# A change to a kernel

A Trainium2 kernel in raw Bass. Each change is traced through the code before it is run; then its result is given, and at the end why.

## The inputs

From the reference program:

~~~python
kernel_name = 'mk_conv_preact_d1_conv_nchw256_54c41c'
_drawn_inputs = setup_inputs
def setup_inputs(seed: int = 0):
    np.random.seed(seed)
    _w = jnp.asarray
    def _rec_inputs():
        import jax
        import jax.numpy as jnp
        _gk = jax.random.key(seed)
        x = -0.0003957 + 1 * jax.random.normal(jax.random.fold_in(_gk, 1), (64, 256, 28, 28), jnp.float32)
        return x
    x = _rec_inputs()
    def _L0_conv_setup():
        import jax, jax.numpy as jnp
        import numpy as np
        from jax import lax
        K = 8
        SCALE = 100.0
        @jax.custom_vjp
        def bin_w(x):
            return jnp.sign(x)
        def _bin_w_fwd(x):
            return (jnp.sign(x), None)
        def _bin_w_bwd(_, g):
            return (g,)
        bin_w.defvjp(_bin_w_fwd, _bin_w_bwd)
        @jax.custom_vjp
        def bin_a(x):
            return jnp.sign(x)
        def _bin_a_fwd(x):
            return (jnp.sign(x), x)
        def _bin_a_bwd(x, g):
            return (g * jnp.clip(2.0 - jnp.abs(2.0 * x), 0.0, None),)
        bin_a.defvjp(_bin_a_fwd, _bin_a_bwd)
        @jax.custom_vjp
        def sdp(m, z, rv):
            return (rv @ z)[0] + m
        def _sdp_fwd(m, z, rv):
            return ((rv @ z)[0] + m, rv)
        def _sdp_bwd(rv, g):
            grad_m = g
            grad_z = rv.T @ g[None, :] * np.sqrt(SCALE)
            return (grad_m, grad_z, jnp.zeros_like(rv))
        sdp.defvjp(_sdp_fwd, _sdp_bwd)
        def _forward(x, M, Z, alpha, rv):
            N = M.size
            m = M.reshape(N)
            z = Z.reshape(K, N)
            A = m * m + jnp.sum(z * z, axis=0) / SCALE
            inv = lax.rsqrt(A)
            m_used = m + lax.stop_gradient(m * inv - m)
            z_used = z + lax.stop_gradient(z * inv - z)
            w = sdp(m_used, z_used, rv)
            bw = bin_w(w).reshape(M.shape)
            ba = bin_a(x)
            out = lax.conv_general_dilated(ba, bw, window_strides=(1, 1), padding=((1, 1), (1, 1)), dimension_numbers=('NCHW', 'OIHW', 'NCHW'))
            return out * alpha
        key = jax.random.key(seed)
        k1, k2, k3, k4, k5 = jax.random.split(key, 5)
        x = jax.random.normal(k1, (64, 256, 28, 28), dtype=jnp.float32)
        M = jax.random.normal(k2, (256, 256, 3, 3), dtype=jnp.float32)
        Z = jax.random.normal(k3, (8, 256, 256, 3, 3), dtype=jnp.float32)
        alpha = jax.random.uniform(k4, (256, 1, 1), dtype=jnp.float32)
        rv = jax.random.normal(k5, (1, 8), dtype=jnp.float32) * np.float32(1.0 / np.sqrt(SCALE))
        return {'x': x, 'M': M, 'Z': Z, 'alpha': alpha, 'rv': rv}
    _L0_conv_all = _L0_conv_setup()
    _L0_conv_in = {k: v for k, v in _L0_conv_all.items() if k in ('M', 'Z', 'alpha', 'rv', )}
    del _L0_conv_all
    return {
        "x": x,
        "L0_conv_M": _L0_conv_in["M"],
        "L0_conv_Z": _L0_conv_in["Z"],
        "L0_conv_alpha": _L0_conv_in["alpha"],
        "L0_conv_rv": _L0_conv_in["rv"],
    }
def setup_inputs(seed=0):
    import zlib
    import numpy as np
    out = dict(_drawn_inputs(seed))
    spreads = {}
    factors = {}
    for name, (base, spread) in spreads.items():
        noise = np.random.default_rng([zlib.crc32(name.encode()), seed]).standard_normal(out[name].shape)
        drawn = base * np.exp(spread * noise) if base else spread * noise
        out[name] = jnp.asarray(drawn.astype(out[name].dtype))
    for name, factor in factors.items():
        out[name] = (out[name] * factor).astype(out[name].dtype)
    return out
~~~

## The kernel

This version passes the check below. Lines that stand in the diff are not repeated here, as marked.

~~~python
from contextlib import ExitStack
import concourse.bass as bass
from concourse import mybir
P = 128
ALU = mybir.AluOpType
ACT = mybir.ActivationFunctionType
BF16 = mybir.dt.bfloat16
F32 = mybir.dt.float32
GROUPS = 32
GN_EPS = 1e-5
Z_SCALE = 100.0
BODY = 8
LOAD_LEAD = 6
STAT_LEAD = 4
# ... lines 15 to 20 stand in the diff
    K, CO, CI, KH, KW = Z.shape
    HALVES = C // P
    assert HALVES == 2 and CO == C and CI == C and N % BODY == 0 and KH == 3 and KW == 3
    PIX = H * W
    TR = H // 2
# ... lines 26 to 37 stand in the diff
    out_v = out.rearrange("n (h p) a b -> n p h (a b)", p=P)
    z_v = Z.rearrange("k o i a b -> o k (i a b)")
    m_v = M.rearrange("o i a b -> o (i a b)")
    alpha_v = alpha.rearrange("(h p) a b -> h p (a b)", p=P)
    with ExitStack() as ctx:
        def sb(name, shape, dt):
            return ctx.enter_context(nc.sbuf_tensor(name, shape, dt))
        def psum(name, shape, dt):
            return ctx.enter_context(nc.psum_tensor(name, shape, dt))
        def sem(name):
            return ctx.enter_context(nc.semaphore(name))
        x_sb = sb("x_sb", [P, BODY, HALVES, PIX], F32)
# ... lines 50 to 64 stand in the diff
        alpha_sb = sb("alpha_sb", [P, HALVES], F32)
# ... lines 66 to 71 stand in the diff
        bn = sb("bn", [P, 2, 2, 6], F32)
        chan = sb("chan", [P, SMALL, 4], F32)
        grp = sb("grp", [P, SMALL, 4], F32)
# ... lines 75 to 81 stand in the diff
        odd_part = sb("odd_part", [P, 2, HALF_PIX], F32)
        even_ps = [psum(f"even_ps{i}", [P, 512], F32) for i in range(4)]
        odd_ps = [psum(f"odd_ps{i}", [P, 512], F32) for i in range(2)]
# ... lines 85 to 91 stand in the diff
        borders_zero = sem("borders_zero")
# ... lines 93 to 116 stand in the diff
        m2_done = sem("m2_done")
        m3_done = sem("m3_done")
        m0_done = sem("m0_done")
        m1_copied = sem("m1_copied")
        diff_done = sem("diff_done")
        odd_part_done = sem("odd_part_done")
        odd_out = sem("odd_out")
        even_out = sem("even_out")
        def need(eng, s, value):
            if not (isinstance(value, int) and value <= 0):
                eng.wait_ge(s, value)
        def rows_of(slot, h, parity):
            return x_sb[:, slot, h, :].rearrange("p (t r w) -> p t r w", r=2, w=W)[:, :, parity, :]
        block = ctx.enter_context(nc.Block())
        @block.sync
        def _(sp):
            sp.dma_start(rv_sb[:], rv.to_broadcast([P, K])).then_inc(consts_loaded, 16)
            for h in range(HALVES):
# ... lines 135 to 144 stand in the diff
                sp.dma_start(x_sb[:, s], x_v[i0 + s]).then_inc(x_loaded[s], 16)
            def store(i0, s):
                sp.wait_ge(odd_out, (i0 + s + 1) * HALVES)
                sp.wait_ge(even_out, (i0 + s + 1) * HALVES)
# ... lines 149 to 157 stand in the diff
                    store(i0, s)
                    t = s + LOAD_LEAD
                    if t < BODY:
                        load(i0, t, first)
                    elif not last:
                        load(i0 + BODY, t - BODY, False)
            body(0, True, False)
            with sp.Fori(BODY, N - 2 * BODY + 1, BODY) as i0:
                body(i0, False, False)
            body(N - BODY, False, True)
            for s in range(BODY):
# ... lines 169 to 185 stand in the diff
                need(pe, grp_copied, i)
                pe.matmul(grp_ps[:, 0:2], avg_sums[:], chan[:, k % SMALL, 0:2], start=True, stop=True)
                pe.matmul(grp_ps[:, 2:4], avg_means[:], chan[:, k % SMALL, 2:4], start=True, stop=True).then_inc(grp_done, 1)
            def product(bank, point, row0, step, s, h, start, stop):
                for ch in range(HALVES):
                    for kw in range(KW):
                        e = points[:, s % SMALL, ch, row0:row0 + step * (TR - 1) + 1:step, kw:kw + W]
                        mm = pe.matmul(bank[:, 0:HALF_PIX], u[:, ch, point, kw, h * P:(h + 1) * P], e,
                                       start=start and ch == 0 and kw == 0,
                                       stop=stop and ch == HALVES - 1 and kw == KW - 1, skip_group_check=True)
                return mm
            def finish(t, k):
                s, h = divmod(k, HALVES)
                need(pe, odd_out, t - 1)
# ... lines 200 to 210 stand in the diff
                    i, t = i0 + s, i0 * HALVES + k
                    if h == 0:
                        pe.wait_ge(points_done, (i + 1) * 3)
                    need(pe, even_out, t - 3)
                    product(even_ps[k % 4], 1, E12, 1, s, h, True, False).then_inc(m1_done, 1)
                    if not (first and k == 0):
                        finish(t - 1, (k - 1) % (BODY * HALVES))
                    pe.wait_ge(m1_copied, t + 1)
                    product(even_ps[k % 4], 2, E12 + TR, 1, s, h, False, False).then_inc(m2_done, 1)
                    if h == 0 and not (last and s + GROUP_LEAD >= BODY):
                        group(i + GROUP_LEAD, s + GROUP_LEAD)
            body(0, True, False)
            with pe.Fori(BODY, N - 2 * BODY + 1, BODY) as i0:
                body(i0, False, False)
            body(N - BODY, False, True)
            finish(TILES - 1, BODY * HALVES - 1)
# ... lines 227 to 253 stand in the diff
            def sums(i0, s):
                act.wait_ge(x_loaded[s], (i0 + BODY) * 2)
                need(act, act_sums_done, (i0 + s) * 2)
                nc.scalar.activation(unread[:, 0], x_sb[:, s, 0], ACT.Copy,
                                     accum_out=chan[:, s % SMALL, 0:1]).then_inc(act_sums_done, 1)
                nc.scalar.activation(unread[:, 1], x_sb[:, s, 0], ACT.Square,
                                     accum_out=chan[:, s % SMALL, 1:2]).then_inc(act_sums_done, 1)
            def copy_group(i, s):
                act.wait_ge(grp_done, i + 1)
# ... lines 263 to 296 stand in the diff
                    if s + ahead < BODY or not last:
                        f(i0 + s + ahead, (s + ahead) % BODY)
                for k in range(BODY * HALVES):
                    s, h = divmod(k, HALVES)
                    t = i0 * HALVES + k
                    act.wait_ge(m1_done, t + 1)
                    need(act, diff_done, t - 1)
                    nc.scalar.activation(m1_two[:, k % 2], even_ps[k % 4][:, 0:HALF_PIX], ACT.Copy,
                                         scale=alpha_two[:, h:h + 1]).then_inc(m1_copied, 1)
                    if h == 0:
                        lead(deviation, s, SIGN_LEAD)
                        if s + STAT_LEAD < BODY:
                            sums(i0, s + STAT_LEAD)
                        elif not last:
                            sums(i0 + BODY, s + STAT_LEAD - BODY)
                    else:
                        lead(copy_group, s, GROUP_LEAD)
                        lead(image_signs, s, SIGN_LEAD)
            body(0, True, False)
            with act.Fori(BODY, N - 2 * BODY + 1, BODY) as i0:
                body(i0, False, False)
            body(N - BODY, False, True)
        @block.gpsimd
        def _(pool):
            made = [0]
            def after(ins):
                made[0] += 1
                ins.then_inc(const_step, 1)
                pool.wait_ge(const_step, made[0])
# ... lines 326 to 331 stand in the diff
                after(nc.gpsimd.affine_select(out=v, in_=v, compare_op=ALU.is_ge, fill=0.0, base=0,
                                              pattern=[[-CPG, P // CPG], [0, CPG]], channel_multiplier=1))
                after(nc.gpsimd.affine_select(out=v, in_=v, compare_op=ALU.is_ge, fill=0.0, base=CPG - 1,
                                              pattern=[[CPG, P // CPG], [0, CPG]], channel_multiplier=-1))
            nc.gpsimd.memset(signs[:], 0.0).then_inc(borders_zero, 1)
            steps = [0]
            def then(ins):
# ... lines 339 to 365 stand in the diff
                n = i * 2 + steps[0]
                mean = grp[:, k, 0:4:2]
                nc.gpsimd.tensor_tensor(mean_sq[:, k], mean, mean, ALU.mult).then_inc(pool_step, 1)
                pool.wait_ge(pool_step, n + 1)
                nc.gpsimd.tensor_tensor(var[:, k], grp[:, k, 1:4:2], mean_sq[:, k], ALU.subtract).then_inc(pool_step, 1)
                pool.wait_ge(pool_step, n + 2)
                if between:
                    between()
                nc.gpsimd.tensor_scalar(var_eps[:, k], var[:, k], 0.0, GN_EPS, ALU.max, ALU.add).then_inc(var_done, 1)
            def odd(t, k):
                s, h = divmod(k, HALVES)
                v = odd_part[:, k % 2].rearrange("p (a b) -> p a b", b=W)
                pool.wait_ge(diff_done, t + 1)
                nc.gpsimd.tensor_tensor(v, v, rows_of(s, h, 1), ALU.add).then_inc(odd_part_done, 1)
            for s in range(GROUP_LEAD):
                variance(s, s)
            def body(i0, first, last):
                for k in range(BODY * HALVES):
                    s, h = divmod(k, HALVES)
                    def odd_before():
                        if not (first and k == 0):
                            odd(i0 * HALVES + k - 1, (k - 1) % (BODY * HALVES))
                    if h == 1 and (s + GROUP_LEAD < BODY or not last):
                        variance(i0 + s + GROUP_LEAD, (s + GROUP_LEAD) % BODY, odd_before)
                    else:
                        odd_before()
            body(0, True, False)
            with pool.Fori(BODY, N - 2 * BODY + 1, BODY) as i0:
                body(i0, False, False)
            body(N - BODY, False, True)
            odd(TILES - 1, BODY * HALVES - 1)
        @block.vector
        def _(dve):
            steps = [0]
            def then(ins):
                steps[0] += 1
                ins.then_inc(dve_step, 1)
                dve.wait_ge(dve_step, steps[0])
            dve.wait_ge(consts_loaded, 16 * (1 + HALVES))
# ... lines 405 to 440 stand in the diff
                if first_output:
                    first_output()
                nc.vector.bn_aggr(chan[:, k, 2:4], bn[:, b].rearrange("p c k -> p (c k)")).then_inc(dve_step, 1)
                dve.wait_ge(dve_step, n + 3)
                if second_output:
                    second_output()
# ... lines 447 to 460 stand in the diff
                sg = signs[:, s % 2]
                pt = points[:, s % SMALL]
                nc.vector.tensor_tensor(pt[:, :, 0:H].rearrange("p h a b -> p h (a b)"), sg[:, :, 0:H * PW],
                                        sg[:, :, 2 * PW:(H + 2) * PW], ALU.subtract).then_inc(points_done, 1)
                pairs = sg[:, :, PW:(H + 1) * PW].rearrange("p h (t r b) -> p h t r b", r=2, b=PW)
                r1, r2 = pairs[:, :, :, 0], pairs[:, :, :, 1]
                nc.vector.tensor_tensor(pt[:, :, E12:E12 + TR], r1, r2, ALU.add).then_inc(points_done, 1)
                nc.vector.tensor_tensor(pt[:, :, E12 + TR:PROWS], r2, r1, ALU.subtract).then_inc(points_done, 1)
            def diff(t, k):
                h = k % HALVES
                dve.wait_ge(m2_done, t + 1)
                dve.wait_ge(m1_copied, t + 1)
                nc.vector.scalar_tensor_tensor(out=odd_part[:, k % 2], in0=even_ps[k % 4][:, 0:HALF_PIX],
                                               scalar=alpha_neg[:, h:h + 1], in1=m1_two[:, k % 2],
                                               op0=ALU.mult, op1=ALU.add).then_inc(diff_done, 1)
            def odd_output(t, k):
                s, h = divmod(k, HALVES)
                dve.wait_ge(m3_done, t + 1)
                dve.wait_ge(odd_part_done, t + 1)
                nc.vector.scalar_tensor_tensor(
                    out=rows_of(s, h, 1), in0=odd_ps[k % 2][:, 0:HALF_PIX].rearrange("p (a b) -> p a b", b=W),
                    scalar=alpha_sb[:, h:h + 1], in1=odd_part[:, k % 2].rearrange("p (a b) -> p a b", b=W),
                    op0=ALU.mult, op1=ALU.add).then_inc(odd_out, 1)
            def even_output(t, k):
                s, h = divmod(k, HALVES)
                dve.wait_ge(m0_done, t + 1)
                nc.vector.scalar_tensor_tensor(
# ... lines 488 to 498 stand in the diff
                    s, h = divmod(k, HALVES)
                    t = i0 * HALVES + k
                    if not (first and k == 0):
                        diff(t - 1, (k - 1) % (BODY * HALVES))
                    if h == 0:
# ... lines 504 to 510 stand in the diff
                        sums(i, (s + STAT_LEAD) % BODY, lambda: odd_output(*before), lambda: even_output(*before))
                    elif not (first and k == 0):
                        odd_output(*before)
                        even_output(*before)
            body(0, True, False)
            with dve.Fori(BODY, N - 2 * BODY + 1, BODY) as i0:
                body(i0, False, False)
            body(N - BODY, False, True)
            diff(TILES - 1, BODY * HALVES - 1)
            odd_output(TILES - 1, BODY * HALVES - 1)
            even_output(TILES - 1, BODY * HALVES - 1)
_INS = ['x', 'L0_conv_M', 'L0_conv_Z', 'L0_conv_alpha', 'L0_conv_rv']
def kernel(**inputs):
    import numpy as _np
    import concourse.bacc as _bacc
    from concourse import mybir as _mybir
    from concourse.bass_utils import run_bass_kernel_spmd as _run
    nc = _bacc.Bacc("TRN2", target_bir_lowering=False, num_devices=1)
    arrays, args = {}, []
    for name in _INS:
        a = _np.ascontiguousarray(inputs[name])
        arrays[f"in_{name}_dram"] = a
        args.append(nc.dram_tensor(f"in_{name}_dram", a.shape, _mybir.dt.from_np(a.dtype), kind="ExternalInput").ap())
    args.append(nc.dram_tensor("out_0_dram", inputs["x"].shape, _mybir.dt.float32, kind="ExternalOutput").ap())
    conv_preact(nc, *args)
    r = _run(nc, [arrays], core_ids=[0])
    return r.results[0]["out_0_dram"]
~~~

## The check

Each version is built for the chip and then run in the instruction-level simulator with its race detector on. The run must end, and the outputs must be finite and agree with the reference within bounds. A version can fail by a data race, a semaphore race, a deadlock, NaN or inf, wrong values, a read of memory that it has not written, or a refusal by the build. The simulator fills memory that was never written with NaN and refuses most reads of bytes that still belong to an earlier tile. The race detector takes semaphore waits and drains, with what follows from them, as order. Queue order serves between TensorE's matmuls and transposes, except in the row-tile case below; on another engine it does not order a compute instruction's write after an earlier compute instruction's read, whatever the distance. It also counts as data races, when nothing orders them, two engines on one PSUM bank and 32-partition quadrant, reads included; two matmuls from different row tiles of one tiling mode into one bank and quadrant; and two Pool instructions in which different Q7 cores both read or both write the same 16 partitions, the cores being counted from each operand's start partition. A wait on an engine's compute instruction covers its earlier compute instructions. Most reads of SBUF or PSUM bytes last written under another tensor's name are refused, padding included.

## Change 1, to the kernel above

~~~diff
--- before.py
+++ after.py
@@ -15,6 +15,9 @@
 GROUP_LEAD = 3
 SIGN_LEAD = 2
 POINT_LEAD = 1
+ZR = 4
+SQ = 2
+QR = 4
 SMALL = 4
 def conv_preact(nc, x, M, Z, alpha, rv, out):
     N, C, H, W = x.shape
@@ -26,12 +29,16 @@
     HALF_PIX = TR * W
     PH, PW = H + 2, W + 2
     TAPS = KH * KW
-    CB = 64
+    CB = 32
     CHUNKS_PER_HALF = CI // CB
     CHUNKS = HALVES * CHUNKS_PER_HALF
     CW = CB * TAPS
     CPG = C // GROUPS
     TILES = N * HALVES
+    PARTS = CHUNKS_PER_HALF // HALVES
+    INV_LAG = 1
+    SIGN_LAG = 3
+    CONST_STEPS = 14
     E12 = H
     PROWS = H + 2 * TR
     x_v = x.rearrange("n (h p) a b -> n p h (a b)", p=P)
@@ -50,15 +57,13 @@
         signs = sb("signs", [P, 2, HALVES, PH * PW], BF16)
         points = sb("points", [P, SMALL, HALVES, PROWS, PW], BF16)
         u = sb("u", [P, HALVES, 4, KW, CO], BF16)
-        z_sb = sb("z_sb", [P, 2, K, CW], F32)
-        m_sb = sb("m_sb", [P, 2, CW], F32)
-        z_sq = sb("z_sq", [P, K, CW], F32)
-        m_sq = sb("m_sq", [P, 2, CW], F32)
-        a_sum = sb("a_sum", [P, 2, CW], F32)
-        root = sb("root", [P, 2, CW], F32)
-        inv = sb("inv", [P, CW], F32)
-        q = sb("q", [P, 2, CW], F32)
-        w_sign = sb("w_sign", [P, 2, 2 * CW], BF16)
+        z_sb = sb("z_sb", [P, ZR, K, CW], F32)
+        m_sb = sb("m_sb", [P, ZR, CW], F32)
+        z_sq = sb("z_sq", [P, SQ, K, CW], F32)
+        m_sq = sb("m_sq", [P, SQ, CW], F32)
+        inv = sb("inv", [P, QR, CW], F32)
+        q = sb("q", [P, QR, CW], F32)
+        w_sign = sb("w_sign", [P, 2, PARTS * CW], BF16)
         g_half = sb("g_half", [P, 2, KH, P], BF16)
         g_sum = sb("g_sum", [P, 2, P], BF16)
         rv_sb = sb("rv_sb", [P, K], F32)
@@ -66,6 +71,8 @@
         alpha_neg = sb("alpha_neg", [P, HALVES], F32)
         alpha_two = sb("alpha_two", [P, HALVES], F32)
         ident = sb("ident", [P, P], BF16)
+        one = sb("one", [P, P], F32)
+        hundredth = sb("hundredth", [P, P], F32)
         avg_sums = sb("avg_sums", [P, P], F32)
         avg_means = sb("avg_means", [P, P], F32)
         unread = sb("unread", [P, 2, PIX], BF16)
@@ -75,7 +82,6 @@
         mean_sq = sb("mean_sq", [P, SMALL, 2], F32)
         var = sb("var", [P, SMALL, 2], F32)
         var_eps = sb("var_eps", [P, SMALL, 2], F32)
-        std = sb("std", [P, SMALL, 2], F32)
         rstd = sb("rstd", [P, SMALL, 2], F32)
         shift = sb("shift", [P, SMALL, 2], F32)
         m1_two = sb("m1_two", [P, 2, HALF_PIX], F32)
@@ -85,7 +91,7 @@
         grp_ps = psum("grp_ps", [P, 512], F32)
         wt_ps = psum("wt_ps", [P, 1024], BF16)
         consts_loaded = sem("consts_loaded")
-        z_loaded = [sem(f"z_loaded{i}") for i in range(2)]
+        z_loaded = [sem(f"z_loaded{i}") for i in range(ZR)]
         x_loaded = [sem(f"x_loaded{i}") for i in range(BODY)]
         stored = [sem(f"stored{i}") for i in range(BODY)]
         const_step = sem("const_step")
@@ -93,24 +99,25 @@
         alpha_ready = sem("alpha_ready")
         pool_step = sem("pool_step")
         dve_step = sem("dve_step")
-        squares_done = sem("squares_done")
-        sq_sum_done = sem("sq_sum_done")
+        z_squares_done = sem("z_squares_done")
+        m_squares_done = sem("m_squares_done")
+        fold_done = sem("fold_done")
         q_done = sem("q_done")
         a_done = sem("a_done")
-        root_done = sem("root_done")
+        inv_done = sem("inv_done")
         w_done = sem("w_done")
         w_sign_done = sem("w_sign_done")
         wt_done = sem("wt_done")
         g_done = sem("g_done")
+        g_half_done = sem("g_half_done")
         u_done = sem("u_done")
         act_sums_done = sem("act_sums_done")
         dve_sums_done = sem("dve_sums_done")
         grp_done = sem("grp_done")
         grp_copied = sem("grp_copied")
         var_done = sem("var_done")
-        std_done = sem("std_done")
-        rstd_step = sem("rstd_step")
         rstd_done = sem("rstd_done")
+        shift_done = sem("shift_done")
         signs_done = sem("signs_done")
         points_done = sem("points_done")
         m1_done = sem("m1_done")
@@ -135,10 +142,11 @@
                 sp.dma_start(alpha_sb[:, h:h + 1], alpha_v[h]).then_inc(consts_loaded, 16)
             def load_chunk(c):
                 h, b = divmod(c, CHUNKS_PER_HALF)
-                need(sp, q_done, c - 1)
-                need(sp, squares_done, 2 * (c - 1))
-                sp.dma_start(z_sb[:, c % 2], z_v[h * P:(h + 1) * P, :, b * CW:(b + 1) * CW]).then_inc(z_loaded[c % 2], 16)
-                sp.dma_start(m_sb[:, c % 2], m_v[h * P:(h + 1) * P, b * CW:(b + 1) * CW]).then_inc(z_loaded[c % 2], 16)
+                need(sp, q_done, c - ZR + 1)
+                need(sp, z_squares_done, c - ZR + 1)
+                need(sp, m_squares_done, c - ZR + 1)
+                sp.dma_start(z_sb[:, c % ZR], z_v[h * P:(h + 1) * P, :, b * CW:(b + 1) * CW]).then_inc(z_loaded[c % ZR], 16)
+                sp.dma_start(m_sb[:, c % ZR], m_v[h * P:(h + 1) * P, b * CW:(b + 1) * CW]).then_inc(z_loaded[c % ZR], 16)
             def load(i0, s, first):
                 if not first:
                     sp.wait_ge(stored[s], i0 * 2)
@@ -149,9 +157,9 @@
                 sp.dma_start(out_v[i0 + s], x_sb[:, s]).then_inc(stored[s], 16)
             for c in range(CHUNKS):
                 load_chunk(c)
-                if c >= CHUNKS - STAT_LEAD:
-                    load(0, c - (CHUNKS - STAT_LEAD), True)
-            for s in range(STAT_LEAD, LOAD_LEAD):
+                if c in (CHUNKS - 5, CHUNKS - 3):
+                    load(0, (c - (CHUNKS - 5)) // 2, True)
+            for s in range(2, LOAD_LEAD):
                 load(0, s, True)
             def body(i0, first, last):
                 for s in range(BODY):
@@ -169,17 +177,23 @@
                 sp.wait_ge(stored[s], 16 * (N // BODY))
         @block.tensor
         def _(pe):
-            def transpose_weights():
-                pe.wait_ge(const_step, 8)
-                for g in range(HALVES * HALVES):
-                    pe.wait_ge(w_sign_done, 2 * (g + 1))
-                    v = w_sign[:, g % 2].rearrange("p (i a b) -> p a b i", a=KH, b=KW)
-                    for kw in range(KW):
-                        r = g * KW + kw
-                        need(pe, g_done, 3 * r)
-                        for kh in range(KH):
-                            mm = pe.transpose(wt_ps[:, kh * P:(kh + 1) * P], v[:, kh, kw, :], ident[:])
-                        mm.then_inc(wt_done, 1)
+            def chunk_a(c):
+                pe.wait_ge(fold_done, c + 1)
+                need(pe, inv_done, c - 3)
+                for k in range(K // 2):
+                    pe.matmul(even_ps[c % 4][:, 0:CW], hundredth[:], z_sq[:, c % SQ, k], start=k == 0, stop=False)
+                pe.wait_ge(m_squares_done, c + 1)
+                pe.matmul(even_ps[c % 4][:, 0:CW], one[:], m_sq[:, c % SQ], start=False, stop=True).then_inc(a_done, 1)
+            def transpose_weights(g):
+                pe.wait_ge(w_sign_done, PARTS * (g + 1))
+                v = w_sign[:, g % 2].rearrange("p (i a b) -> p a b i", a=KH, b=KW)
+                for kw in range(KW):
+                    r = g * KW + kw
+                    need(pe, g_done, 2 * r)
+                    need(pe, g_half_done, r)
+                    for kh in range(KH):
+                        mm = pe.transpose(wt_ps[:, kh * P:(kh + 1) * P], v[:, kh, kw, :], ident[:])
+                    mm.then_inc(wt_done, 1)
             def group(i, k):
                 pe.wait_ge(act_sums_done, 2 * (i + 1))
                 pe.wait_ge(dve_sums_done, i + 1)
@@ -200,11 +214,18 @@
                 product(odd_ps[k % 2], 3, 1, 2, s, h, True, True).then_inc(m3_done, 1)
                 pe.wait_ge(diff_done, t + 1)
                 product(even_ps[k % 4], 0, 0, 2, s, h, False, True).then_inc(m0_done, 1)
-            transpose_weights()
-            for i in range(GROUP_LEAD):
+            pe.wait_ge(const_step, CONST_STEPS)
+            for c in range(CHUNKS + SIGN_LAG):
+                if c < CHUNKS:
+                    chunk_a(c)
+                if c >= SIGN_LAG and c % PARTS == SIGN_LAG - 1 and c >= PARTS + SIGN_LAG - 1:
+                    transpose_weights((c - SIGN_LAG + 1) // PARTS - 1)
+                if c == CHUNKS - 1:
+                    group(0, 0)
+            for i in range(1, GROUP_LEAD):
                 group(i, i)
             pe.wait_ge(u_done, 2 * HALVES * HALVES * KW)
-            pe.wait_ge(g_done, 3 * HALVES * HALVES * KW)
+            pe.wait_ge(g_done, 2 * HALVES * HALVES * KW)
             def body(i0, first, last):
                 for k in range(BODY * HALVES):
                     s, h = divmod(k, HALVES)
@@ -227,27 +248,24 @@
         @block.scalar
         def _(act):
             def chunk_squares(c):
-                act.wait_ge(z_loaded[c % 2], 32 * (c // 2 + 1))
-                need(act, a_done, c)
-                nc.scalar.activation(z_sq[:], z_sb[:, c % 2], ACT.Square).then_inc(squares_done, 1)
-                nc.scalar.activation(m_sq[:, c % 2], m_sb[:, c % 2], ACT.Square).then_inc(squares_done, 1)
-            def chunk_root(c):
+                act.wait_ge(z_loaded[c % ZR], 32 * (c // ZR + 1))
+                need(act, a_done, c - SQ + 1)
+                nc.scalar.activation(z_sq[:, c % SQ], z_sb[:, c % ZR], ACT.Square).then_inc(z_squares_done, 1)
+            def chunk_inv(c):
                 act.wait_ge(a_done, c + 1)
-                need(act, w_done, c - 1)
-                nc.scalar.activation(root[:, c % 2], a_sum[:, c % 2], ACT.Sqrt).then_inc(root_done, 1)
+                need(act, w_done, c - QR + 1)
+                nc.scalar.activation(inv[:, c % QR], even_ps[c % 4][:, 0:CW],
+                                     ACT.Abs_reciprocal_sqrt).then_inc(inv_done, 1)
             def chunk_sign(c):
                 act.wait_ge(w_done, c + 1)
-                g = c // 2
+                g, part = divmod(c, PARTS)
                 need(act, wt_done, KW * (g - 1))
-                nc.scalar.activation(w_sign[:, g % 2, (c % 2) * CW:(c % 2 + 1) * CW], q[:, c % 2],
+                nc.scalar.activation(w_sign[:, g % 2, part * CW:(part + 1) * CW], q[:, c % QR],
                                      ACT.Sign).then_inc(w_sign_done, 1)
             def copy_taps(r):
                 g, kw = divmod(r, KW)
                 h, ch = divmod(g, HALVES)
-                act.wait_ge(wt_done, r + 1)
-                need(act, u_done, 2 * (r - 1))
-                nc.scalar.activation(g_half[:, r % 2], wt_ps[:, 0:KH * P].rearrange("p (a o) -> p a o", o=P),
-                                     ACT.Copy, scale=0.5).then_inc(g_done, 1)
+                act.wait_ge(g_half_done, r + 1)
                 nc.scalar.activation(u[:, ch, 0, kw, h * P:(h + 1) * P], wt_ps[:, 0:P], ACT.Copy).then_inc(g_done, 1)
                 nc.scalar.activation(u[:, ch, 3, kw, h * P:(h + 1) * P], wt_ps[:, 2 * P:3 * P],
                                      ACT.Copy, scale=-1.0).then_inc(g_done, 1)
@@ -263,34 +281,40 @@
                 nc.scalar.activation(grp[:, s % SMALL], grp_ps[:, 0:4], ACT.Copy).then_inc(grp_copied, 1)
             def deviation(i, s):
                 act.wait_ge(var_done, i + 1)
-                nc.scalar.activation(std[:, s % SMALL], var_eps[:, s % SMALL], ACT.Sqrt).then_inc(std_done, 1)
+                nc.scalar.activation(rstd[:, s % SMALL], var_eps[:, s % SMALL],
+                                     ACT.Abs_reciprocal_sqrt).then_inc(rstd_done, 1)
             def image_signs(i, s):
-                act.wait_ge(rstd_done, i + 1)
+                act.wait_ge(shift_done, i + 1)
                 need(act, points_done, 3 * (i - 1))
                 for h in range(HALVES):
                     o = signs[:, s % 2, h].rearrange("p (a b) -> p a b", b=PW)[:, 1:H + 1, 1:W + 1]
                     nc.scalar.activation(o, x_sb[:, s, h].rearrange("p (a b) -> p a b", b=W), ACT.Sign,
                                          bias=shift[:, s % SMALL, h:h + 1],
                                          scale=rstd[:, s % SMALL, h:h + 1]).then_inc(signs_done, 1)
-            for c in range(CHUNKS + 2):
+            for c in range(CHUNKS + SIGN_LAG):
                 if c < CHUNKS:
                     chunk_squares(c)
-                if 1 <= c <= CHUNKS:
-                    chunk_root(c - 1)
-                if c >= 2:
-                    chunk_sign(c - 2)
-                    if c % 2 == 1:
+                if INV_LAG <= c < CHUNKS + INV_LAG:
+                    chunk_inv(c - INV_LAG)
+                if c >= SIGN_LAG:
+                    chunk_sign(c - SIGN_LAG)
+                    if c % PARTS == SIGN_LAG - 1:
                         for kw in range(KW):
-                            copy_taps((c - 3) // 2 * KW + kw)
-            for s in range(STAT_LEAD):
+                            copy_taps(((c - SIGN_LAG + 1) // PARTS - 1) * KW + kw)
+                if c == CHUNKS - 2:
+                    sums(0, 0)
+                if c == CHUNKS - 1:
+                    sums(0, 1)
+            copy_group(0, 0)
+            deviation(0, 0)
+            act.wait_ge(borders_zero, 1)
+            image_signs(0, 0)
+            for s in range(2, STAT_LEAD):
                 sums(0, s)
-            for s in range(GROUP_LEAD):
+            for s in range(1, GROUP_LEAD):
                 copy_group(s, s)
-            for s in range(SIGN_LEAD):
-                deviation(s, s)
-            act.wait_ge(borders_zero, 1)
-            for s in range(SIGN_LEAD):
-                image_signs(s, s)
+            deviation(1, 1)
+            image_signs(1, 1)
             act.wait_ge(alpha_ready, 2)
             def body(i0, first, last):
                 def lead(f, s, ahead, groups=False):
@@ -326,6 +350,10 @@
             after(nc.gpsimd.memset(ident[:], 0.0))
             after(nc.gpsimd.affine_select(out=ident[:], in_=ident[:], compare_op=ALU.not_equal, fill=1.0, base=0,
                                           pattern=[[-1, P]], channel_multiplier=1))
+            for diag, value in ((one, 1.0), (hundredth, 1.0 / Z_SCALE)):
+                after(nc.gpsimd.memset(diag[:], 0.0))
+                after(nc.gpsimd.affine_select(out=diag[:], in_=diag[:], compare_op=ALU.not_equal, fill=value, base=0,
+                                              pattern=[[-1, P]], channel_multiplier=1))
             for avg, value in ((avg_sums, 1.0 / (CPG * PIX)), (avg_means, 1.0 / CPG)):
                 v = avg[:].rearrange("p (g c) -> p g c", c=CPG)
                 after(nc.gpsimd.memset(avg[:], value))
@@ -339,27 +367,28 @@
                 steps[0] += 1
                 ins.then_inc(pool_step, 1)
                 pool.wait_ge(pool_step, steps[0])
-            def chunk_sum(c):
-                pool.wait_ge(squares_done, 2 * (c + 1))
-                k = K // 2
-                while k > 1:
-                    then(nc.gpsimd.tensor_tensor(z_sq[:, 0:k], z_sq[:, 0:k], z_sq[:, k:2 * k], ALU.add))
-                    k //= 2
-                nc.gpsimd.tensor_tensor(z_sq[:, 0], z_sq[:, 0], z_sq[:, 1], ALU.add).then_inc(sq_sum_done, 1)
+            def chunk_fold(c):
+                pool.wait_ge(z_loaded[c % ZR], 32 * (c // ZR + 1))
+                need(pool, a_done, c - SQ + 1)
+                nc.gpsimd.tensor_tensor(m_sq[:, c % SQ], m_sb[:, c % ZR], m_sb[:, c % ZR],
+                                        ALU.mult).then_inc(m_squares_done, 1)
+                pool.wait_ge(z_squares_done, c + 1)
+                nc.gpsimd.tensor_tensor(z_sq[:, c % SQ, 0:K // 2], z_sq[:, c % SQ, 0:K // 2],
+                                        z_sq[:, c % SQ, K // 2:K], ALU.add).then_inc(fold_done, 1)
             def combine_taps(r):
                 g, kw = divmod(r, KW)
                 h, ch = divmod(g, HALVES)
-                pool.wait_ge(g_done, 3 * r + 1)
+                pool.wait_ge(g_half_done, r + 1)
                 then(nc.gpsimd.tensor_tensor(g_sum[:, r % 2], g_half[:, r % 2, 0], g_half[:, r % 2, 2], ALU.add))
                 for point, op in ((1, ALU.add), (2, ALU.subtract)):
                     nc.gpsimd.tensor_tensor(u[:, ch, point, kw, h * P:(h + 1) * P], g_sum[:, r % 2],
                                             g_half[:, r % 2, 1], op).then_inc(u_done, 1)
-            for c in range(CHUNKS + 3):
+            for c in range(CHUNKS + SIGN_LAG):
                 if c < CHUNKS:
-                    chunk_sum(c)
-                if c >= 3 and c % 2 == 1:
+                    chunk_fold(c)
+                if c >= SIGN_LAG and c % PARTS == SIGN_LAG - 1:
                     for kw in range(KW):
-                        combine_taps((c - 3) // 2 * KW + kw)
+                        combine_taps(((c - SIGN_LAG + 1) // PARTS - 1) * KW + kw)
             def variance(i, s, between=None):
                 pool.wait_ge(grp_copied, i + 1)
                 k = s % SMALL
@@ -405,36 +434,28 @@
             nc.vector.tensor_scalar(alpha_neg[:], alpha_sb[:], -1.0, None, ALU.mult).then_inc(alpha_ready, 1)
             nc.vector.tensor_scalar(alpha_two[:], alpha_sb[:], 2.0, None, ALU.mult).then_inc(alpha_ready, 1)
             def chunk_q(c):
-                dve.wait_ge(z_loaded[c % 2], 32 * (c // 2 + 1))
-                need(dve, w_sign_done, c - 1)
+                dve.wait_ge(z_loaded[c % ZR], 32 * (c // ZR + 1))
+                need(dve, w_sign_done, c - QR + 1)
                 for k in range(K):
                     ins = nc.vector.scalar_tensor_tensor(
-                        out=q[:, c % 2], in0=z_sb[:, c % 2, k], scalar=rv_sb[:, k:k + 1],
-                        in1=m_sb[:, c % 2] if k == 0 else q[:, c % 2], op0=ALU.mult, op1=ALU.add)
+                        out=q[:, c % QR], in0=z_sb[:, c % ZR, k], scalar=rv_sb[:, k:k + 1],
+                        in1=m_sb[:, c % ZR] if k == 0 else q[:, c % QR], op0=ALU.mult, op1=ALU.add)
                     if k < K - 1:
                         then(ins)
                 ins.then_inc(q_done, 1)
-            def chunk_a(c):
-                dve.wait_ge(sq_sum_done, c + 1)
-                need(dve, root_done, c - 1)
-                nc.vector.scalar_tensor_tensor(out=a_sum[:, c % 2], in0=z_sq[:, 0], scalar=1.0 / Z_SCALE,
-                                               in1=m_sq[:, c % 2], op0=ALU.mult, op1=ALU.add).then_inc(a_done, 1)
             def chunk_w(c):
-                dve.wait_ge(root_done, c + 1)
-                then(nc.vector.reciprocal(inv[:], root[:, c % 2]))
+                dve.wait_ge(inv_done, c + 1)
                 dve.wait_ge(q_done, c + 1)
-                nc.vector.tensor_tensor(q[:, c % 2], q[:, c % 2], inv[:], ALU.mult).then_inc(w_done, 1)
-            for c in range(CHUNKS + 1):
-                if c >= 1:
-                    chunk_a(c - 1)
-                if c < CHUNKS:
-                    chunk_q(c)
-                if c >= 1:
-                    chunk_w(c - 1)
+                nc.vector.tensor_tensor(q[:, c % QR], q[:, c % QR], inv[:, c % QR], ALU.mult).then_inc(w_done, 1)
+            def halve_taps(r):
+                dve.wait_ge(wt_done, r + 1)
+                need(dve, u_done, 2 * (r - 1))
+                nc.vector.tensor_scalar(g_half[:, r % 2].rearrange("p a o -> p (a o)"), wt_ps[:, 0:KH * P],
+                                        0.5, None, ALU.mult).then_inc(g_half_done, 1)
             def sums(i0, s, first_output=None, second_output=None):
                 dve.wait_ge(x_loaded[s], (i0 + BODY) * 2)
                 b, k = s % 2, s % SMALL
-                n = (i0 + s) * 3 + steps_images
+                n = (i0 + s) * 3 + (K - 1) * CHUNKS
                 for c in range(2):
                     nc.vector.bn_stats(bn[:, b, c], x_sb[:, s, 1, c * HALF_PIX:(c + 1) * HALF_PIX]).then_inc(dve_step, 1)
                 dve.wait_ge(dve_step, n + 2)
@@ -447,14 +468,11 @@
                 nc.vector.scalar_tensor_tensor(out=chan[:, k, 3:4], in0=chan[:, k, 2:3],
                                                scalar=chan[:, k, 2:3], in1=chan[:, k, 3:4],
                                                op0=ALU.mult, op1=ALU.add).then_inc(dve_sums_done, 1)
-            steps_images = steps[0]
-            def reciprocal_std(i, s):
-                dve.wait_ge(std_done, i + 1)
+            def negative_mean(i, s):
+                dve.wait_ge(rstd_done, i + 1)
                 k = s % SMALL
-                nc.vector.reciprocal(rstd[:, k], std[:, k]).then_inc(rstd_step, 1)
-                dve.wait_ge(rstd_step, i + 1)
                 nc.vector.scalar_tensor_tensor(out=shift[:, k], in0=grp[:, k, 0:4:2], scalar=-1.0,
-                                               in1=rstd[:, k], op0=ALU.mult, op1=ALU.mult).then_inc(rstd_done, 1)
+                                               in1=rstd[:, k], op0=ALU.mult, op1=ALU.mult).then_inc(shift_done, 1)
             def image_points(i, s):
                 dve.wait_ge(signs_done, HALVES * (i + 1))
                 need(dve, m0_done, HALVES * (i - SMALL + 1))
@@ -488,11 +506,23 @@
                     out=rows_of(s, h, 0), in0=even_ps[k % 4][:, 0:HALF_PIX].rearrange("p (a b) -> p a b", b=W),
                     scalar=alpha_sb[:, h:h + 1], in1=rows_of(s, h, 0),
                     op0=ALU.mult, op1=ALU.add).then_inc(even_out, 1)
-            for s in range(STAT_LEAD):
+            for c in range(CHUNKS + SIGN_LAG):
+                if c < CHUNKS:
+                    chunk_q(c)
+                if c >= SIGN_LAG - 1 and c - SIGN_LAG + 1 < CHUNKS:
+                    chunk_w(c - SIGN_LAG + 1)
+                if c >= SIGN_LAG and c % PARTS == SIGN_LAG - 1:
+                    for kw in range(KW):
+                        halve_taps(((c - SIGN_LAG + 1) // PARTS - 1) * KW + kw)
+                if c == CHUNKS - 2:
+                    sums(0, 0)
+                if c == CHUNKS - 1:
+                    sums(0, 1)
+            negative_mean(0, 0)
+            image_points(0, 0)
+            for s in range(2, STAT_LEAD):
                 sums(0, s)
-            for s in range(SIGN_LEAD):
-                reciprocal_std(s, s)
-            image_points(0, 0)
+            negative_mean(1, 1)
             dve.wait_ge(alpha_ready, 2)
             def body(i0, first, last):
                 for k in range(BODY * HALVES):
@@ -504,7 +534,7 @@
                         if s + POINT_LEAD < BODY or not last:
                             image_points(i0 + s + POINT_LEAD, (s + POINT_LEAD) % BODY)
                         if s + SIGN_LEAD < BODY or not last:
-                            reciprocal_std(i0 + s + SIGN_LEAD, (s + SIGN_LEAD) % BODY)
+                            negative_mean(i0 + s + SIGN_LEAD, (s + SIGN_LEAD) % BODY)
                     before = (t - 1, (k - 1) % (BODY * HALVES))
                     if h == 1 and (s + STAT_LEAD < BODY or not last):
                         i = i0 if s + STAT_LEAD < BODY else i0 + BODY
~~~

### Trace

**Step 1. The hunks, in order.**
- New constants `ZR = 4`, `SQ = 2`, `QR = 4`. `CB` goes from 64 to 32, with `PARTS`, `INV_LAG = 1`, `SIGN_LAG = 3` and `CONST_STEPS = 14`.
- Buffers: `z_sb`, `m_sb`, `inv` and `q` become four-slot rings, `z_sq` becomes two-slot and `m_sq` stays two-slot. `a_sum`, `root` and `std` go; `one` and `hundredth` arrive.
- Semaphores: `squares_done` splits into z and m. `fold_done`, `inv_done`, `g_half_done` and `shift_done` are new. `z_loaded` has four entries.
- SP: chunk loads use the ring, and two image loads stay among them.
- PE: `chunk_a` accumulates squares in `even_ps[c % 4]`, transposes take a group argument, and one wait on `const_step` opens the stream.
- ACT: `chunk_inv` reads PSUM with `Abs_reciprocal_sqrt`, `copy_taps` loses the halving, and the prologue is reordered.
- Pool: two more diagonal constants; `chunk_fold` replaces `chunk_sum`.
- DVE: `chunk_a` is removed and `halve_taps` added. `sums` takes its base from `(K - 1) * CHUNKS`, and the first two `sums` move into the chunk loop.

**Step 2. Numbers.** C = 256, K = 8 and H = W = 28. So CHUNKS_PER_HALF = 256 // 32 = 8, CHUNKS = 16, CW = 32 * 9 = 288 and PARTS = 8 // 2 = 4. A `w_sign` group holds 4 * 288 = 1152 = 128 * 9 elements, which fits the `(i a b)` view.

**Step 3. Space and operands.** In SBUF, z_sb is 4*8*288*4 = 36864 bytes, the same as the earlier 2*8*576*4, and z_sq likewise stays at 18432. `a_sum` and `root` leave, and `one` and `hundredth` add 1024 bytes. Net growth is negative. PSUM is unchanged at eight banks (4 + 2 + 1 + 1). The fp32 matmul output is 288 columns, under one bank. `halve_taps` runs on VectorE, which may read PSUM. `chunk_fold` on Pool touches only SBUF. No operand here breaks a stated rule. The Trainium skill does not list `Abs_reciprocal_sqrt` by name; it warns about the accuracy of `Rsqrt`, a different member.

**Step 4. Does `const_step` reach 14?** PE begins with `pe.wait_ge(const_step, CONST_STEPS)`. The only increment is `ins.then_inc(const_step, 1)` inside Pool's `after`. The calls are:
- `ident`: one memset and one affine_select, giving 2.
- `for diag, value in ((one, 1.0), (hundredth, 1.0 / Z_SCALE))`: two trips of memset plus affine_select, giving 4, running total 6.
- `for avg, value in (...)`: two trips of one memset and two affine_selects, giving 6, running total 12.

Before the change the count was 2 + 6 = 8, which matches the removed `pe.wait_ge(const_step, 8)`. The hunk at old lines 326 to 331 shows every line between `after` and the two printed affine_selects, so no call is hidden there. The `signs` memset that follows increments `borders_zero` instead. The final value is 12 and the wait asks for 14, so PE never passes its first instruction.

**Step 5. What stops behind PE?** `a_done` is incremented only by `chunk_a` on PE, so it stays 0.
- ACT runs `chunk_squares(0)`, then `chunk_squares(1)` (its need is 1 - 2 + 1 = 0, so no wait), then `chunk_inv(0)` with `act.wait_ge(a_done, 1)`. It stops.
- Pool folds chunks 0 and 1, then for chunk 2 needs `a_done` at 1. It stops.
- DVE runs `chunk_q` 0, 1 and 2, then `chunk_w(0)` waits for `inv_done` 1. It stops.
- SP loads chunks 0 to 3. Chunks 4 and 5 need counts of 1 and 2 from q, z squares and m squares, which arrive. Chunk 6 needs `z_squares_done` 3, and only 2 exist. It stops.

All five streams are blocked with no increment outstanding.

**Step 6. Could a race be reported before that stop?** The reload of `z_sb[:, 0]` for chunk 4 waits on all readers of slot 0: `q_done`, `z_squares_done` and `m_squares_done`, each at 1. Those same waits place the earlier waiters on `z_loaded[0]` (value 32) before its next increments, so intermediate counts cannot meet a wait of 32 from a mixture. Pool's in-place fold waits for `z_squares_done`, and its halves are read and written at matching partitions, so each core keeps its own 16. `chunk_q` waits on `dve_step` after each of its first seven steps. Its next chunk writes a different `q` slot and bumps `dve_step` only from DVE. The reached prefix has no unordered pair.

**Step 7. Is the count in `sums` sound, taken separately?** `n = (i0 + s) * 3 + (K - 1) * CHUNKS` gives 7 * 16 = 112 for image 0. But `sums(0, 0)` is placed at `c == CHUNKS - 2`, that is c = 14, after `chunk_q(14)`. By then `chunk_q` has run 15 times and `then` has made 15 * 7 = 105 increments. `chunk_w` and `halve_taps` do not touch `dve_step`. The two `bn_stats` bring it to 107, and `dve.wait_ge(dve_step, n + 2)` asks for 114. Only DVE increments `dve_step`, so DVE would wait on itself. This is a second stop of the same kind, independent of Step 4 and reached only if PE had been released.

**Step 8. Remaining places, briefly.** `chunk_a(c)` rewrites bank c % 4 after `inv_done` c - 3, which covers ACT's read of chunk c - 4. `chunk_inv` overwrites `inv` slot c % 4 after `w_done` c - 3. `w_sign` group reuse waits for `wt_done` at KW * (g - 1). The next transpose round waits for `g_done` 2r and `g_half_done` r, covering both readers of `wt_ps`. ACT's tap copies wait for `g_half_done`, so ACT and DVE do not read the `wt_ps` bank together, the collision the Trainium skill's PSUM page describes even for two reads. In the first round these orders hold, so nothing else comes ahead of the stop.

**Step 9. Weighing.** The certain fault met first is the opening PE wait for 14 against a final 12, on every schedule. The DVE wait of 114 against 107 is also certain but lies later. Both are waits that nothing can satisfy, and no race, build refusal or bad value is seen before them. The forecast is a hang.

Verdict before the run: it deadlocks (chance of passing: 2 in 100).

### Result

The version deadlocked.

~~~text
DeadlockException: Deadlock detected!
simulate(): machine quiescent with 8 timeline(s) still parked — deadlock:
  The program has branches, so an instruction said to be still to come may never run.
  Core 0: PE is stuck at I-353 (EventSemaphore, just before kernel.py:184): const_step (Sem121) is 12 and must be >= 14. Everything found on this core that adds to it has run; PL I-2851 (TensorScalarAffineSelect, kernel.py:362) is the last in program order.
  Core 0: SP is stuck at I-75 (EventSemaphore, just before kernel.py:148): z_squares_done (Sem126) is 2 and must be >= 3. ACT I-2133 (Activation, kernel.py:253) would add 1, but comes 2 instructions after I-2130, where ACT is stuck; 13 more instructions would add to it.
  Core 0: PL is stuck at I-2864 (TensorTensor, kernel.py:373): a_done (Sem130) is 0 and must be >= 1. PE I-359 (Matmult, kernel.py:186) would add 1, but comes 5 instructions after I-353, where PE is stuck; 15 more instructions would add to it.
  Core 0: ACT is stuck at I-2130 (Activation, kernel.py:257): a_done (Sem130) is 0 and must be >= 1. PE I-359 (Matmult, kernel.py:186) would add 1, but comes 5 instructions after I-353, where PE is stuck; 15 more instructions would add to it.
  Core 0: DVE is stuck at I-3391 (EventSemaphore, just before kernel.py:449): inv_done (Sem131) is 0 and must be >= 1. ACT I-2130 (Activation, kernel.py:257) would add 1, but ACT is stuck at it; 15 more instructions would add to it.
~~~

## Trying a fix

Step 4 found it: PE's `const_step` is 12 and must be 14, since `CONST_STEPS = 14` miscounts `after`'s 2 + 4 + 6 calls; the `a_done` and `inv_done` waits follow. Step 7's 114 against 107 is mended too: both DVE `sums` must follow `chunk_q(15)`, whose `then` waits would otherwise pass three increments early.

~~~diff
--- before.py
+++ after.py
@@ -39,5 +39,5 @@
     INV_LAG = 1
     SIGN_LAG = 3
-    CONST_STEPS = 14
+    CONST_STEPS = 12
     E12 = H
     PROWS = H + 2 * TR
@@ -515,7 +515,6 @@
                     for kw in range(KW):
                         halve_taps(((c - SIGN_LAG + 1) // PARTS - 1) * KW + kw)
-                if c == CHUNKS - 2:
+                if c == CHUNKS - 1:
                     sums(0, 0)
-                if c == CHUNKS - 1:
                     sums(0, 1)
             negative_mean(0, 0)
~~~

PE passes at 12, the final count, with all constants built. DVE reaches `sums(0, 0)` with `dve_step` at 16 * 7 = 112, so its waits ask for 114 and 115, and the next image's for 117 and 118. `group(0, 0)` waits for the later sums, but they need only `inv_done` 14 and the loaded images, so no cycle appears. The remaining risk is a fault beyond the old stop, such as the values of `Abs_reciprocal_sqrt`. Chance of passing: 87 in 100.

The patched version passed the check.

The run confirms that the patched version ends with no race and right values; it was not run on a chip. The patch cures both waits, but no run tested the `sums` hunk alone. It gives up image 0's DVE statistics before `chunk_q(15)`; they could stay there if `n` and `steps[0]` counted both kinds of increment, or if `sums` had a semaphore of its own, so "must follow" is too strong. "need only `inv_done` 14" is false: `need(dve, w_sign_done, c - QR + 1)` also asks for 12.

## Why change 1 failed

A wait above a semaphore's final count never ends; that comes from the message and the code's arithmetic. Before the change the constant wait equalled the number of `after` calls, and every `chunk_q` ran before the first `sums`.

The second stop has a rule of its own: a wait computed for a point in program order holds only if all the increments it assumes come before that point. If the engine that waits is the only one that adds, it waits on itself.

A chip would hang too: the Trainium skill's page on debugging hangs names an unsatisfiable set of semaphore waits as a usual cause. Not run on a chip.

The trace in hindsight. Step 4 decided it, and Step 5 named each engine's parking place as the message does. Step 7's second fault also recounts, but no run shows that stop alone, since PE blocks first. Step 7 stops at DVE's wait on itself; the early `sums(0, 0)` would also have put the `then` counts of `chunk_q(15)` three behind, so a smaller `n` would not have been enough. The first result settles that no race is reported before the deadlock. Step 8's later rounds were not reached there; the patched version runs through them and passes.

To carry over. When a change adds or removes steps counted by one semaphore, or moves counted code to another point in program order, recount the increments made before each hard-coded or computed wait value, both the total (`CONST_STEPS`) and the count at that point in program order (`n` in `sums`, and `steps[0]` in the `then` calls that come after it).
